# A change to a kernel

A Trainium2 kernel in raw Bass. Each change is traced through the code before it is run; then its result is given, and at the end why.

## The inputs

The reference program's inputs, by name, type and shape:

~~~text
L0_attn_x: float32 [2, 1024, 128]
L0_attn_time_mix_k: float32 [1, 1, 128]
L0_attn_time_mix_v: float32 [1, 1, 128]
L0_attn_time_mix_r: float32 [1, 1, 128]
L0_attn_time_decay: float32 [128]
L0_attn_time_first: float32 [128]
L0_attn_Wk: float32 [128, 128]
L0_attn_Wv: float32 [128, 128]
L0_attn_Wr: float32 [128, 128]
L0_attn_Wo: float32 [128, 128]
L0_ffn_Ws: float32 [128, 8]
L0_ffn_bs: float32 [8]
L0_ffn_Wg: float32 [8, 128, 344]
L0_ffn_Wu: float32 [8, 128, 344]
L0_ffn_Wd: float32 [8, 344, 128]
L1_attn_Wq: float32 [128, 128]
L1_attn_Wk: float32 [128, 128]
L1_attn_Wv: float32 [128, 128]
L1_attn_Wg: float32 [128, 128]
L1_attn_Wo: float32 [128, 128]
L1_attn_gn_w: float32 [128]
L1_attn_gn_b: float32 [128]
L1_ffn_rw1: float32 [128, 128]
L1_ffn_rb1: float32 [128]
L1_ffn_rw2: float32 [128, 8]
L1_ffn_rb2: float32 [8]
L1_ffn_we1: float32 [8, 128, 512]
L1_ffn_be1: float32 [8, 512]
L1_ffn_we2: float32 [8, 512, 128]
L1_ffn_be2: float32 [8, 128]
~~~

## The kernel

This version passes the check below. Parts that the changes do not touch are left out, as marked.

~~~python
from contextlib import ExitStack
import numpy as np
import concourse.bass as bass
from concourse import mybir
F32 = mybir.dt.float32
F32R = mybir.dt.float32r
BF16 = mybir.dt.bfloat16
I32 = mybir.dt.int32
ALU = mybir.AluOpType
ACT = mybir.ActivationFunctionType
AX = mybir.AxisListType
P = 128
NB, S = 2, 1024
T = NB * S
NT = S // P
HALF = 512
NH = S // HALF
HT = HALF // P
E, K = 8, 2
F0, F1 = 344, 512
CH = [-(-F0 // P), -(-F1 // P)]
W0, W1 = 2 * F0 + CH[0] * P, F1 + CH[1] * P
WE = [W0, W1]
WD = [2 * F0, F1]
KIND = {0: 0, 2: 0, 3: 1, 5: 1}
CALL = {0: 0, 2: 1, 3: 0, 5: 1}
SUB = {0: 0, 2: 1, 3: 2, 5: 3}
GRP = 4
NSB = GRP * -(-(K * S // P + E - 1) // GRP)
NS = NB * NSB
SKIP = NSB - (K * S // P + E - 1)
NG = NS // GRP
BODY = 2 * GRP
NR = NS // BODY
NEXT = {0: 1, 2: 3, 3: 4}
BESIDE = {0: "idx", 1: "te", 2: "weights", 4: "res0", 5: "res1"}
AHEAD = {"sum": 3, "centre": 4, "square": 5, "var": 6}
POOL_ADDS = [(0, 0), (2, 0), (3, 0), (3, 1), (5, 0)]
DVE_ADDS = [(0, 1), (2, 1), (5, 1)]
WARM = {"centred": 5, "guess": 12, "logits": 12, "count": 5}
HR = 4
LAG = 3
H, DH = 16, 8
NCH = S // P
EPS = 1e-5
BETWEEN = [(4, 1, {"sum": 3, "square": 4, "var": 4, "tr": NCH - 2}),
           (5, 0, {"square": 0, "var": 0, "tr": 1, "z": 2, "logits": 3, "pick": 4, "count": 4, "slots": 5, "tanh": 5})]
RSQRT_MAGIC = float(0x5F3759DF)
MIX, DECAY, FIRST, RB1 = 0, 3, 4, 5
WS = 6
BS = WS + 2 * E
NCOL = BS + 2 * E
K_ID, K_BLOCK, K_GQ, K_GK = (P * i for i in range(4))
K_TIE = 4 * P
K_SEG = K_TIE + E * E
K_ONE = K_SEG + E * NT
K_J = K_ONE + E
K_QMASK = K_J + NSB
K_G128 = K_QMASK + 4
K_QUAD = K_G128 + 1
K_PART = K_QUAD + 4
NCONST = K_PART + 3
B_TRI, B_ONE, B_SEL = 0, P, 2 * P
NBC = B_SEL + E * P
M_MIX, M_O, M_QK, M_VG, M_RO, M_R1 = 0, 3 * P, 4 * P, 8 * P, 10 * P, 11 * P
NSQ = 12 * P
NBIAS = F1 + P
class Steps:
    def __init__(self, sem, names):
        self.sem, self.names = sem, list(names)
    def done(self, rnd, name):
        return rnd * len(self.names) + (self.names.index(name) + 1)
def heads(ap, *sizes):
    if len(sizes) == 2:
        return ap.rearrange("p (a b) -> p a b", a=sizes[0])
    return ap.rearrange("p (a b c) -> p a b c", a=sizes[0], b=sizes[1])
def norm_round(f, b):
    return f * NB + b
def norm_slot(f, b):
    return b if f in KIND else 1
def build_block(nc, x_in, w0_in, w1_in, cols_in, sq_in, gn_in, const_in, bconst_in, bias_in, rope_in, decay_in, out):
    ctx = ExitStack()
    with ctx:
        def sb(name, shape, dt=F32):
            return ctx.enter_context(nc.sbuf_tensor(name, shape, dt))
        def sem(name):
            return ctx.enter_context(nc.semaphore(name))
        xs_dram = [nc.dram_tensor(f"slots_in{b}", [NSB * P, P], F32).ap() for b in range(NB)]
        ys_dram = [nc.dram_tensor(f"slots_out{b}", [NSB * P, P], F32).ap() for b in range(NB)]
        x = sb("x", [P, NB * NT, P])
        w = sb("w", [P, 2 * E * W0], F32R)
        colv = sb("colv", [P, NCOL])
        sq = sb("sq", [P, NSQ])
        const = sb("const", [P, NCONST])
        bconst = sb("bconst", [P, NBC], BF16)
        bparts = sb("bparts", [P, NBIAS], BF16)
        gn = sb("gn", [P, 2 * P])
        rope = sb("rope", [P, 2, NCH, DH])
        decay = sb("decay", [P, H * P])
        stat = sb("stat", [P, 4, NT])
        xn = sb("xn", [P, 2, NT, P])
        xnT = sb("xnT", [P, 1 + S])
        zT = sb("zT", [P, S])
        lg = sb("lg", [P, NT * E])
        beats = sb("beats", [P, 2, NT * E * E])
        rank = sb("rank", [P, NT * E])
        pick = sb("pick", [P, K, NT * E])
        sel = sb("sel", [P, NT * E], BF16)
        picked = sb("picked", [P, K, NT * E])
        two = sb("two", [P, K * NT])
        gap = sb("gap", [P, 2, NT])
        count = sb("count", [P, 5, E * NT])
        tiles_i = sb("tiles_i", [P, E], I32)
        tiles = sb("tiles", [P, 3, E])
        slot = sb("slot", [P, NT * E])
        ended = sb("ended", [P, NSB, E])
        owner = sb("owner", [P, NSB])
        cw = sb("cw", [P, NB, K, NT])
        idx = sb("idx", [P, NB, K * NT], I32)
        te = sb("te", [P, NS], I32)
        xs = sb("xs", [P, 2, GRP, P])
        xT_hi = sb("xT_hi", [P, 2, GRP * P], F32R)
        xT_lo = sb("xT_lo", [P, 2, GRP * P], F32R)
        gate = sb("gate", [P, 2, F0])
        h = sb("h", [P, 2, CH[1] * P])
        hT_hi = sb("hT_hi", [P, HR, CH[1] * P], F32R)
        hT_lo = sb("hT_lo", [P, HR, CH[1] * P], F32R)
        y_lo = sb("y_lo", [P, 2, 2, P])
        ys = sb("ys", [P, 2, GRP, P])
        yg = sb("yg", [P, K, NT, P])
        AR = 9344
        arena = sb("arena", [P, AR])
        cursor = [0]
        def carve(*shape):
            n = int(np.prod(shape))
            ap = arena[:, cursor[0]:cursor[0] + n]
            cursor[0] += n
            assert cursor[0] <= AR
            return heads(ap, *shape) if len(shape) > 1 else ap
        stage = [carve(E, W0)]
        start = yg[:, :, :, :].rearrange("p a b c -> p (a b c)")
        bconst_raw, bias_raw = start[:, 0:NBC], start[:, NBC:NBC + NBIAS]
        bias_part = start[:, 0:NBIAS // 2].bitcast(BF16)
        cursor[0] = 0
        stage.append(carve(E, W1))
        cursor[0] = 0
        rw_pp, rw_aa, rw_bb = (carve(1 + S) for _ in range(3))
        rw_ex = carve(NH, 4, HALF)
        rw_th = zT[:]
        rw_t = carve(HALF)
        rw_w = carve(6, P)
        rw_v = carve(5)
        cursor[0] = 0
        r_t1, r_t2 = (carve(2 * P) for _ in range(2))
        r_qk, r_qkg = (carve(2, 2 * P) for _ in range(2))
        r_v = carve(3, P)
        r_gate = carve(NCH, P)
        r_kT, r_qgT = carve(4, P), carve(P)
        r_qm = heads(beats[:, 0, :], 4, P)
        r_A = carve(2, H * P)
        r_kv, r_S = carve(P), carve(P)
        r_o = r_og = carve(NH, HALF)
        r_ogT = heads(r_A[:, 0, 0:S], NH, HALF)
        r_osq = beats[:, 1, :]
        r_st = carve(3, HT * H)
        r_mean = carve(HT * H)
        bank = [ctx.enter_context(nc.psum_tensor(f"bank{i}", [P, HALF], F32)) for i in range(8)]
# ... lines 168 to 195 left out
        NEWTON = [f"newton{i}{s}" for i in range(3) for s in "abcd"]
        SETUP = Steps(sem("setup"), ["bconst", "p1", "r1", "b1", "p2", "r2", "m2", "b2", "p3", "m3", "b3"])
        NORM = Steps(sem("nm_dve"), [f"{s}{i}" for s in ("sum", "cen", "var") for i in range(NH)]
                   + ["eps", "guess"] + NEWTON + [f"xn{i}" for i in range(NH)])
        NM_PE = Steps(sem("nm_pe"), [f"tr{i}" for i in range(NH)])
        NM_ACT = Steps(sem("nm_act"), [f"{s}{i}" for s in ("sq", "xnT") for i in range(NH)])
        ROUTE = ["lg", "gt", "eq", "tie", "beat", "rank", "sel", "pick0", "pick1", "picked", "two", "gap",
                 "cnt", "pre", "sum", "tile127", "tiles_i", "tiles", "end", "start", "before", "base", "slot", "mine",
                 "pos", "idx", "ended", "owner", "te", "w0", "w1"]
        RT_PE = [Steps(sem("rt0_pe"), ["logits", "count"]), Steps(sem("rt1_pe"), ["z0", "z1", "logits", "count"])]
        RT_ACT = [Steps(sem("rt0_act"), ["tanh"]), Steps(sem("rt1_act"), ["z0", "z1", "tanh"])]
        RT_DVE = [Steps(sem("rt0_dve"), ROUTE), Steps(sem("rt1_dve"), ROUTE + ["res0", "res1"])]
        ADDS = ["a0"] + [s for t in range(1, NT) for s in (f"a{t}", f"b{t - 1}")] + [f"b{NT - 1}"]
        ADD_DVE = Steps(sem("add_dve"), ADDS)
        ADD_POOL = Steps(sem("add_pool"), [f"{n}{s}_{i}" for i in range(NH) for n in "mx" for s in range(K)])
# ... lines 211 to 225 left out
        EX = [ExpertSems(0), ExpertSems(1)]
        RW_SET = Steps(sem("rw_set"), [f"omm{i}" for i in range(3)] + [f"w{i}" for i in range(6)]
                       + ["neg", "pp0", "aa0", "bb0"])
        RW_EXP = Steps(sem("rw_exp"), ["exp"])
        RW_EXPS = Steps(sem("rw_exps"), [f"exp{i}" for i in range(NH)])
        RW_PE = Steps(sem("rw_pe"), [f"{s}{i}" for s in "krv" for i in range(NH)])
        RW_INV = Steps(sem("rw_inv"), [f"{s}{i}" for s in ("ln", "inv") for i in range(NH)])
        RW_OUT = Steps(sem("rw_out"), [f"o{i}" for i in range(NH)])
        RW_POOL = Steps(sem("rw_pool"), [f"{s}{i}" for i in range(NH) for s in ("d1", "den")])
        RW_ACT = Steps(sem("rw_act"), [f"th{i}" for i in range(NH)])
        RW_DVE = Steps(sem("rw_dve"), [f"{s}{i}" for i in range(NH) for s in ("pp", "e1b", "e2b", "p", "e1", "e2")]
# ... lines 237 to 239 left out
        RW_ADD = Steps(sem("rw_add"), [f"x{i}" for i in range(NH)])
        RE_PE = Steps(sem("re_pe"), ["proj0", "tr0", "proj1"]
# ... lines 242 to 246 left out
        RO_PE = Steps(sem("ro_pe"), [s for i in range(NH) for s in (f"oT{i}", f"o{i}")])
        KT = [f"kT{{0}}_{q}" for q in range(4)] + ["qgT{0}"]
        RE_ACT = Steps(sem("re_act"), ["v0", "gate0"] + [s.format(0) for s in KT] + ["v1", "gate1"]
# ... lines 250 to 254 left out
        RO_ACT = Steps(sem("ro_act"), ["oc1", "sq1"] + [f"oT{i}" for i in range(NH)])
        GN = [["sum", "cen"], ["var", "eps", "guess"] + NEWTON, ["norm", "gw"], ["gb", "og"]]
        ROPE = ["t1_", "t2_", "qk", "qg", "kg"]
        RE_DVE = Steps(sem("re_dve"), [f"{s}0" for s in ROPE] + ["qm0"]
# ... lines 259 to 263 left out
        RO_DVE = Steps(sem("ro_dve"), [n + "_1" for part in GN for n in part] + [f"x{i}" for i in range(NH)])
        block = ctx.enter_context(nc.Block())
        def w_of(k, e, start, n):
            view = heads(w[:, 0:2 * E * WE[k]], E, 2 * WE[k])[:, bass.ds(e, 1), start:start + n]
            return view.rearrange("p a b -> p (a b)")
        def w_part(k, e, lo):
            own = w[:, 2 * e * WE[k]:2 * (e + 1) * WE[k]]
            down = own[:, 2 * WD[k]:].rearrange("p (c s d) -> p c s d", c=CH[k], s=2)[:, :, lo, :]
            return own[:, lo * WD[k]:(lo + 1) * WD[k]], down
        def w_raw(k, e):
            own = stage[k][:, e, :]
            return own[:, 0:WD[k]], heads(own[:, WD[k]:], CH[k], P)
        def group(slots, q):
            b, g = divmod(q, NG // NB)
            return slots[b].rearrange("(j p) d -> p j d", p=P)[:, g * GRP:(g + 1) * GRP, :]
        def transposed(f, b):
            return yg[:, 0, :, :].rearrange("p a b -> p (a b)") if (f, b) == (5, 0) else xnT[:, 1:1 + S]
        def compared(f, b):
            if (f, b) == (5, 0):
                half = yg[:, 1, :, :].rearrange("p a b -> p (a b)")
                return half[:, 0:NT * E * E], half[:, NT * E * E:2 * NT * E * E]
            return beats[:, 0, :], beats[:, 1, :]
        def squares(f):
            return beats[:, :, :].rearrange("p a b -> p (a b)") if f in (1, 2) else zT[:]
        def norm_views(f, b, i):
            rows = slice(b * NT + i * HT, b * NT + (i + 1) * HT)
            return (xn[:, norm_slot(f, b), i * HT:(i + 1) * HT, :], x[:, rows, :],
                    *(stat[:, a, i * HT:(i + 1) * HT] for a in range(4)))
        def per_token(ap):
            return ap.unsqueeze(2).to_broadcast([P, HT, P])
        def tiles_by(j):
            return 1 + SKIP if isinstance(j, int) and j == NS - 1 - SKIP else 1
        def expert_loop(eng, first, body, rest):
            first()
            body(0, True, False)
            with eng.Fori(1, NR - 1) as r:
                body(r, False, False)
            body(NR - 1, False, True)
            rest()
# ... lines 303 to 307 left out
            def load_x(b):
                rows = slice(b * NT, (b + 1) * NT)
                sp.dma_start(x[:, rows, :], x_in[:, rows, :]).then_inc(ld_x[b], 16)
            def zero(b):
                for q in range(b * NG // NB, (b + 1) * NG // NB):
                    sp.dma_start(group(xs_dram, q), ys[:, q % 2, :, :]).then_inc(st_zero[b], 16)
# ... lines 314 to 357 left out
            def after(steps, rnd, name):
                pe.wait_ge(steps.sem, steps.done(rnd, name))
            def keep_warm(n, to):
                for _ in range(n):
                    mm(to[:], bconst[:, 0:P], bconst[:, 0:HALF], start=True, stop=True)
            def norm(f, b, spare=None):
                if spare is not None:
                    after(NORM, norm_round(f, b), f"cen{NH - 1}")
                    keep_warm(WARM["centred"], spare)
                    after(NORM, norm_round(f, b), "guess")
                    keep_warm(WARM["guess"], spare)
                for i in range(NH):
                    norm_half(f, b, i, ntr[i])
            def norm_half(f, b, i, to):
                after(NORM, norm_round(f, b), f"xn{i}")
                for t in range(HT):
                    last = nc.tensor.transpose(to[:, t * P:(t + 1) * P], xn[:, norm_slot(f, b), i * HT + t, :], ident)
                last.then_inc(NM_PE.sem, 1)
            def route(f, b, spare=None, last=False):
                route_logits(f, b)
                if spare is not None:
                    keep_warm(WARM["logits"], spare)
                route_count(f, b, rbank)
                if last:
                    after(RT_DVE[KIND[f]], CALL[f] * NB + b, "gap")
                    keep_warm(WARM["count"], spare)
            def route_logits(f, b):
                if KIND[f] == 1:
                    after(NM_ACT, norm_round(f, b), f"xnT{NH - 1}")
                    for i in range(NH):
                        route_hidden(f, b, i, zbank[i])
                route_scores(f, b, rbank)
            def route_hidden(f, b, i, to):
                mm(to[:], sq[:, M_R1:M_R1 + P], transposed(f, b)[:, i * HALF:(i + 1) * HALF], start=True, stop=True)\
                    .then_inc(RT_PE[1].sem, 1)
            def route_scores(f, b, to):
                k = KIND[f]
                src = (xnT[:, 1:1 + S], zT)[k]
                for t in range(NT):
                    if k == 0 and t % HT == 0:
                        after(NM_ACT, norm_round(f, b), f"xnT{t // HT}")
                    elif t % HT == 0:
                        after(RT_ACT[1], CALL[f] * NB + b, f"z{t // HT}")
                    last = mm(to[:, t * E:(t + 1) * E], src[:, t * P:(t + 1) * P],
                              colv[:, WS + k * E:WS + (k + 1) * E], start=True, stop=True)
                last.then_inc(RT_PE[k].sem, 1)
            def route_count(f, b, to):
                k = KIND[f]
                after(RT_DVE[k], CALL[f] * NB + b, "sel")
                mm(to[:, 64:128], bconst[:, B_TRI:B_TRI + P], sel[:], start=True, stop=True)
                mm(to[:, 128:192], bconst[:, B_ONE:B_ONE + P], sel[:], start=True, stop=True).then_inc(RT_PE[k].sem, 1)
# ... lines 409 to 412 left out
                def load_owner(j, i):
                    pe.reg_load(owners[i % len(owners)], te[0:1, bass.ds(j, 1)])
                def owner_of(i):
                    return pe.snap(owners[i % len(owners)], min_val=0, max_val=E - 1)
                def transpose_in(q, i, passes):
                    pe.wait_ge(ld_xs[i], 16 * (SUB[f] * NR + passes))
                    for t in range(GRP):
                        last = nc.tensor.transpose(xT[:, t * P:(t + 1) * P], xs[:, i, t, :], ident)
                    last.then_inc(ex.xT_ready, 1)
# ... lines 422 to 440 left out
                def transpose_h(j, i):
                    pe.wait_ge(ex.h_done, v0 + (j + 1 + 2))
                    pe.wait_ge(ex.lo_ready, v0 + (j + 1))
                    for c in range(ch):
                        last = nc.tensor.transpose(hT[i % 2][:, c * P:(c + 1) * P], h[:, i % 2, c * P:(c + 1) * P], ident)
                    last.then_inc(ex.hT_ready, tiles_by(j))
# ... lines 447 to 461 left out
                def first():
                    after(RT_DVE[k], CALL[f] * NB, "te")
                    after(RT_DVE[k], CALL[f] * NB + NB - 1, "pre")
                    if CALL[f] == 0:
                        pe.wait_ge(split_lo, 2 * (k + 1) * E)
                    load_owner(0, 0)
                    load_owner(1, 1)
                    transpose_in(0, 0, 1)
# ... lines 470 to 487 left out
                def rest():
                    for i in range(LAG - SKIP):
                        project_down(NS - LAG + i, BODY - LAG + i, owner_of(BODY - LAG + i), (NS - LAG + i) // 2)
# ... lines 491 to 505 left out
            def rwkv_out(b):
                for i in range(NH):
                    after(RW_DVE, b, f"rwkv{i}")
                    for t in range(HT):
                        last = mm(bank[6 + i][:, t * P:(t + 1) * P], rw_ex[:, i, 0, t * P:(t + 1) * P], sq[:, M_O:M_O + P],
                                  start=True, stop=True)
                    last.then_inc(RW_OUT.sem, 1)
            o = bank[7]
            def project(b, c):
                xt = xnT[:, 1 + c * P:1 + (c + 1) * P]
                if c >= 1:
                    after(RE_DVE, b, f"t2_{c - 1}")
                    after(RE_ACT, b, f"gate{c - 1}")
                if c >= 2:
                    after(RE_DVE, b, f"kvm{c - 2}")
                mm(bank[0][:], xt, sq[:, M_QK:M_QK + 4 * P], start=True, stop=True)
                mm(bank[1][:, 0:2 * P], xt, sq[:, M_VG:M_VG + 2 * P], start=True, stop=True).then_inc(RE_PE.sem, 1)
            def transpose(b, c):
                after(RE_DVE, b, f"kg{c}")
                for j, src in enumerate((r_qk[:, c % 2, 0:P], r_qk[:, c % 2, P:2 * P], r_qkg[:, c % 2, 0:P])):
                    last = nc.tensor.transpose(bank[2][:, j * P:(j + 1) * P], src, ident)
                last.then_inc(RE_PE.sem, 1)
            def within(b, c, q):
                after(RE_DVE, b, f"A{c}_{q}")
                for hd in range(4 * q, 4 * q + 4):
                    at = (c % HT) * P + hd * DH
                    last = mm(o[:, at:at + DH], r_A[:, c % 2, hd * P:(hd + 1) * P],
                              r_v[:, c % 3, hd * DH:(hd + 1) * DH],
                              start=False, stop=(hd == H - 1), skip_group_check=True)
                last.then_inc(RE_PE.sem, 1)
            def retention_start(b):
                after(NM_ACT, norm_round(4, b), f"xnT{NH - 1}")
                if b:
                    after(RE_DVE, b - 1, f"kvm{NCH - 1}")
                project(b, 0)
                transpose(b, 0)
                project(b, 1)
# ... lines 543 to 589 left out
            def between_left(b, c):
                f_next, b_next, at = BETWEEN[b]
                if c == at["tr"]:
                    after(NM_ACT, norm_round(f_next, b_next), f"xnT{NH - 1}")
                v = CALL.get(f_next, 0) * NB + b_next
                if c == at.get("z"):
                    after(RT_ACT[1], v, f"z{NH - 1}")
                if c == at.get("logits"):
                    after(RT_DVE[1], v, "lg")
                if c == at.get("count"):
                    after(RT_DVE[1], v, "pre")
# ... lines 601 to 660 left out
        def _(act):
            def after(steps, rnd, name):
                act.wait_ge(steps.sem, steps.done(rnd, name))
            def run(dst, src, func, steps, **kw):
                nc.scalar.activation(dst, src, func, **kw).then_inc(steps.sem, 1)
            def split_weights(k, es):
                for e in es:
                    act.wait_ge(ld_w[e], 16 * (k + 1))
                    for dst, src in zip(w_part(k, e, 0), w_raw(k, e)):
                        nc.scalar.activation(dst, src, ACT.Copy).then_inc(split_hi, 1)
            def norm(f, b):
                norm_squares(f, b)
                norm_copy(f, b)
            def norm_squares(f, b):
                for i in range(NH):
                    after(NORM, norm_round(f, b), f"cen{i}")
                    centred = xn[:, norm_slot(f, b), i * HT:(i + 1) * HT, :]
                    run(heads(squares(f)[:, i * HALF:(i + 1) * HALF], HT, P), centred, ACT.Square, NM_ACT)
            def norm_copy(f, b):
                for i in range(NH):
                    norm_copy_half(f, b, i, ntr[i])
            def norm_copy_half(f, b, i, src):
                after(NM_PE, norm_round(f, b), f"tr{i}")
                run(transposed(f, b)[:, i * HALF:(i + 1) * HALF], src[:], ACT.Copy, NM_ACT)
            def route(f, b):
                route_hidden(f, b)
                route_weights(f, b)
            def route_hidden(f, b):
                if KIND[f] == 1:
                    for i in range(NH):
                        route_hidden_half(f, b, i, zbank[i])
            def route_hidden_half(f, b, i, src):
                after(RT_PE[1], CALL[f] * NB + b, f"z{i}")
                run(zT[:, i * HALF:(i + 1) * HALF], src[:], ACT.Silu, RT_ACT[1], bias=colv[:, RB1:RB1 + 1])
            def route_weights(f, b):
                k = KIND[f]
                v = CALL[f] * NB + b
                after(RT_DVE[k], v, "gap")
                run(gap[:, 1, :], gap[:, 0, :], ACT.Tanh, RT_ACT[k], scale=0.5)
            def experts(f):
# ... lines 701 to 703 left out
                def split_x(q, i):
                    act.wait_ge(ex.xT_ready, vq + (q + 1))
                    nc.scalar.activation(xT_hi[:, i, :], xT[:], ACT.Copy).then_inc(ex.xhi_ready, 1)
                def silu(j, i):
                    act.wait_ge(ex.up_ready, v0 + (j + 1))
                    if k == 0:
                        nc.scalar.activation(gate[:, i % 2, :], up[2 * (i % 2)][:, 0:F0], ACT.Silu).then_inc(ex.gate_ready, tiles_by(j))
                    else:
                        act.wait_ge(ex.hT_ready, v0 + (j + 1))
                        nc.scalar.activation(h[:, i % 2, :], up[2 * (i % 2)][:], ACT.Silu).then_inc(ex.h_done, tiles_by(j))
                def split_h(j, i):
                    act.wait_ge(ex.hT_ready, v0 + (j + 1 + 2))
                    act.wait_ge(ex.down_done, v0 + (j + 1))
                    nc.scalar.activation(hT_hi[:, i % HR, 0:ch * P], hT[i % 2][:, 0:ch * P], ACT.Copy).then_inc(ex.hi_ready, tiles_by(j))
                def copy_y(pair, i):
                    act.wait_ge(ex.down_done, v0 + (2 * pair + 2 + HR))
                    y = ybank[:].rearrange("p (t s d) -> p t s d", t=2, s=2)
                    nc.scalar.activation(y_lo[:, i, :, :], y[:, :, 1, :], ACT.Copy).then_inc(ex.y_lo_copied, 1)
                def first():
                    split_x(0, 0)
                def body(r, is_first, is_last):
                    for i in range(BODY):
# ... lines 726 to 729 left out
                        if not is_last or i < BODY - SKIP:
                            silu(j, i)
                        if is_last and i == AHEAD["square"] and f in NEXT:
                            norm_squares(NEXT[f], 0)
                        if t == 2 and not (is_last and i > GRP):
# ... lines 735 to 737 left out
                def rest():
                    for m in range(2):
                        copy_y(NS // 2 - 2 + m, m)
                expert_loop(act, first, body, rest)
            def rwkv_exp(b, i):
                after(RW_DVE, b, f"e2{i}")
                ex = rw_ex[:, i, :, :].rearrange("p a b -> p (a b)")
                run(ex, ex, ACT.Exp, RW_EXPS)
            def rwkv_inverse(b):
                for i in range(NH):
                    after(RW_POOL, b, f"den{i}")
                    after(RW_DVE, b, f"n2{i}")
                    run(rw_ex[:, i, 3, :], rw_ex[:, i, 1, :], ACT.Ln, RW_INV)
                for i in range(NH):
                    after(RW_INV, b, f"ln{i}")
                    run(rw_ex[:, i, 3, :], rw_ex[:, i, 3, :], ACT.Exp, RW_INV, scale=-1.0)
            def rwkv_gate(b):
                if b:
                    after(RW_DVE, b - 1, f"rwkv{NH - 1}")
                for i in range(NH):
                    after(RW_PE, b, f"r{i}")
                    run(rw_th[:, i * HALF:(i + 1) * HALF], bank[4 + i][:], ACT.Tanh, RW_ACT, scale=0.5)
            def copy_v(b, c):
                after(RE_PE, b, f"proj{c}")
                if c >= 3:
                    after(RE_PE, b, f"out{c - 3}_3")
                if b and c % HT == 0:
                    after((RE_DVE, RO_DVE)[c // HT], b - 1, f"og_{c // HT}")
                run(r_v[:, c % 3, :], bank[1][:, 0:P], ACT.Copy, RE_ACT)
                run(r_gate[:, c, :], bank[1][:, P:2 * P], ACT.Silu, RE_ACT)
            def copy_T(b, c):
                after(RE_PE, b, f"tr{c}")
                for q in range(4):
                    run(r_kT[:, q, :], bank[2][:, P:2 * P], ACT.Copy, RE_ACT, scale=const[:, K_QUAD + q:K_QUAD + q + 1])
                run(r_qgT, bank[2][:, 2 * P:3 * P], ACT.Copy, RE_ACT)
            def copy_o(b, i):
                after(RE_PE, b, f"out{i * HT + HT - 1}_3")
                run(r_o[:, i, :], bank[7][:], ACT.Copy, (RE_ACT, RO_ACT)[i])
            def square(b, i):
                after((RE_DVE, RO_DVE)[i], b, f"cen_{i}")
                run(r_osq, r_o[:, i, :], ACT.Square, (RE_ACT, RO_ACT)[i])
            def retention_start(b):
                copy_v(b, 0)
                copy_T(b, 0)
                copy_v(b, 1)
            def retention(b):
                for c in range(NCH):
                    if c == HT:
                        copy_o(b, 0)
                    if c + 1 < NCH:
                        copy_T(b, c + 1)
                    if c + 2 < NCH:
                        copy_v(b, c + 2)
                    if c == HT:
                        square(b, 0)
                    between(b, c)
                copy_o(b, 1)
            def between(b, c):
                f_next, b_next, at = BETWEEN[b]
                if c == at["square"]:
                    norm_squares(f_next, b_next)
                if c == at["tr"]:
                    norm_copy(f_next, b_next)
                if c == at.get("z"):
                    for i in range(NH):
                        route_hidden_half(f_next, b_next, i, ntr[i])
                if c == at.get("tanh"):
                    route_weights(f_next, b_next)
            def retention_end(b):
                square(b, 1)
                for i in range(NH):
                    after(RO_PE, b, f"oT{i}")
                    run(r_ogT[:, i, :], bank[3][:], ACT.Copy, RO_ACT)
# ... lines 811 to 856 left out
        def _(pool):
# ... lines 858 to 860 left out
            def after(steps, rnd, name):
                pool.wait_ge(steps.sem, steps.done(rnd, name))
            def bias_setup():
                def step(ins):
                    ins.then_inc(SETUP.sem, 1)
# ... lines 866 to 887 left out
                def step(ins):
                    ins.then_inc(RW_SET.sem, 1)
# ... lines 890 to 903 left out
            def offset(b, s, t):
                return bass.IndirectOffsetOnAxis(idx[:, b, s * NT + t:s * NT + t + 1], 0)
            def scatter_row(f, b):
                after(RT_DVE[KIND[f]], CALL[f] * NB + b, "idx")
                if f == 0:
                    pool.wait_ge(st_zero[b], 16 * NG // NB)
                for s in range(K):
                    for t in range(NT):
                        pool.indirect_dma_start(xs_dram[b], offset(b, s, t), xn[:, norm_slot(f, b), t, :], None)\
                            .then_inc(scatter, 16)
                pool.wait_ge(scatter, 16 * K * NT * (NB * SUB[f] + b + 1))
                pool.sem_inc(scattered, 1)
            def gather_row(f, b):
                n = NB * SUB[f] + b
                for i in range(2):
                    pool.wait_ge(EX[KIND[f]].st_ys[i], 16 * (CALL[f] * NG // 2 + (b + 1) * NG // NB // 2 + 1))
                if n:
                    pool.wait_ge(added, n)
                for t in range(NT):
                    for s in range(K):
                        pool.indirect_dma_start(yg[:, s, t, :], None, ys_dram[b], offset(b, s, t)).then_inc(gathered[t], 16)
# ... lines 925 to 942 left out
            def norm(f, b):
                n = norm_round(f, b)
                var, y, t = (stat[:, a, :] for a in range(1, 4))
                def step(ins):
                    ins.then_inc(NORM.sem, 1)
                last = "guess"
                for i in range(3):
                    after(NORM, n, last)
                    step(nc.gpsimd.tensor_tensor(t, y, y, ALU.mult))
                    after(NORM, n, f"newton{i}a")
                    step(nc.gpsimd.tensor_tensor(t, t, var, ALU.mult))
                    after(NORM, n, f"newton{i}b")
                    step(nc.gpsimd.tensor_scalar(t, t, -0.5, 1.5, ALU.mult, ALU.add))
                    after(NORM, n, f"newton{i}c")
                    step(nc.gpsimd.tensor_tensor(y, y, t, ALU.mult))
                    last = f"newton{i}d"
                after(NORM, n, last)
                for i in range(NH):
                    dst, _, _, _, root, _ = norm_views(f, b, i)
                    step(nc.gpsimd.tensor_tensor(dst, dst, per_token(root), ALU.mult))
            def rwkv_denominators(b):
                for i in range(NH):
                    den, e1, e2 = (rw_ex[:, i, a, :] for a in range(1, 4))
                    after(RW_DVE, b, f"bb{i}")
                    nc.gpsimd.tensor_tensor(den, e1, rw_bb[:, i * HALF:(i + 1) * HALF], ALU.mult).then_inc(RW_POOL.sem, 1)
                    after(RW_POOL, b, f"d1{i}")
                    nc.gpsimd.tensor_tensor(den, den, e2, ALU.add).then_inc(RW_POOL.sem, 1)
            bias_setup()
            scatter_row(0, 0)
            scatter_row(0, 1)
            rwkv_setup()
            gather_row(0, 0)
            add(0, 0)
            gather_row(0, 1)
            rwkv_denominators(0)
            norm(2, 0)
            rwkv_denominators(1)
            scatter_row(2, 0)
            scatter_row(2, 1)
            gather_row(2, 0)
            add(2, 0)
            gather_row(2, 1)
            scatter_row(3, 0)
            scatter_row(3, 1)
            gather_row(3, 0)
            add(3, 0)
            gather_row(3, 1)
            add(3, 1)
            norm(4, 1)
            norm(5, 0)
            scatter_row(5, 0)
            scatter_row(5, 1)
            gather_row(5, 0)
            add(5, 0)
            gather_row(5, 1)
        @block.vector
        def _(dve):
            V = nc.vector
            def after(steps, rnd, name):
                dve.wait_ge(steps.sem, steps.done(rnd, name))
            def split_weights(k, es):
                for e in es:
                    for i, (dst, src, hi) in enumerate(zip(w_part(k, e, 1), w_raw(k, e), w_part(k, e, 0))):
                        dve.wait_ge(split_hi, 2 * (k * E + e) + i + 1)
                        V.tensor_tensor(dst, src, hi.bitcast(F32), ALU.subtract).then_inc(split_lo, 1)
            def rsqrt_guess(steps, r, var, y, tag=""):
                after(steps, r, "eps" + tag)
                V.tensor_scalar(y.bitcast(I32), var.bitcast(I32), -0.5, RSQRT_MAGIC, ALU.mult, ALU.add).then_inc(steps.sem, 1)
            def newton(steps, r, var, y, t, tag=""):
                last = "guess"
                for i in range(3):
                    after(steps, r, last + tag)
                    V.scalar_tensor_tensor(t, y, -0.5, y, ALU.mult, ALU.mult).then_inc(steps.sem, 1)
                    after(steps, r, f"newton{i}a{tag}")
                    V.tensor_tensor(t, t, var, ALU.mult).then_inc(steps.sem, 1)
                    after(steps, r, f"newton{i}b{tag}")
                    V.scalar_tensor_tensor(y, t, 1.5, y, ALU.add, ALU.mult).then_inc(steps.sem, 2)
                    last = f"newton{i}d"
                after(steps, r, last + tag)
            def norm(f, b):
                norm_centred(f, b)
                norm_vars(f, b)
                norm_scaled(f, b)
            def norm_centred(f, b):
                for i in range(NH):
                    norm_sum(f, b, i)
                for i in range(NH):
                    norm_centre(f, b, i)
            def norm_scaled(f, b):
                norm_root(f, b)
                for i in range(NH):
                    norm_scale(f, b, i)
            def norm_vars(f, b):
                for i in range(NH):
                    norm_var(f, b, i)
            def norm_centre(f, b, i):
                n = norm_round(f, b)
                after(NORM, n, f"sum{NH - 1}")
                if n:
                    after(NM_PE, n - 1, f"tr{NH - 1}")
                if f > 0:
                    dve.wait_ge(scattered, NB * (max(SUB[g] for g in KIND if g < f)) + norm_slot(f, b) + 1)
                dst, src, total, _, _, _ = norm_views(f, b, i)
                V.scalar_tensor_tensor(dst, per_token(total), -1.0 / P, src, ALU.mult, ALU.add).then_inc(NORM.sem, 1)
            def norm_root(f, b):
                newton(NORM, norm_round(f, b), stat[:, 1, :], stat[:, 2, :], stat[:, 3, :])
            def norm_scale(f, b, i):
                after(NORM, norm_round(f, b), f"newton2d")
                dst, _, _, _, y, _ = norm_views(f, b, i)
                V.tensor_tensor(dst, dst, per_token(y), ALU.mult).then_inc(NORM.sem, 1)
            def norm_sum(f, b, i):
                n = norm_round(f, b)
                if f - 1 in KIND:
                    dve.wait_ge(added, NB * SUB[f - 1] + b + 1)
                if n:
                    after(NORM, n - 1, f"xn{NH - 1}")
                _, src, total, _, _, _ = norm_views(f, b, i)
                V.tensor_reduce(total, src, AX.X, ALU.add).then_inc(NORM.sem, 1)
            def norm_var(f, b, i):
                n = norm_round(f, b)
                after(NM_ACT, n, f"sq{i}")
                var = norm_views(f, b, i)[3]
                V.tensor_reduce(var, heads(squares(f)[:, i * HALF:(i + 1) * HALF], HT, P), AX.X, ALU.add).then_inc(NORM.sem, 1)
                if i == NH - 1:
                    after(NORM, n, f"var{i}")
                    V.tensor_scalar(stat[:, 1, :], stat[:, 1, :], 1.0 / P, EPS, ALU.mult, ALU.add).then_inc(NORM.sem, 1)
                    rsqrt_guess(NORM, n, stat[:, 1, :], stat[:, 2, :])
            def route_residual(f, b):
                for i in range(NH):
                    route_part(f, b, rbank, f"res{i}")
            def route_pick(f, b, src):
                for part in ("gt", "eq", "tie", "beat", "rank", "sel"):
                    route_part(f, b, src, part)
                route_part(f, b, src, "two")
            def route_slots(f, b, src):
                for part in ("cnt", "tiles", "end", "slot", "idx", "te"):
                    route_part(f, b, src, part)
            def route_second(f):
                route_pick(f, 1, rbank)
                for part in ("cnt", "tiles", "end", "slot"):
                    route_part(f, 1, rbank, part)
            def ahead(f, i):
                if f in NEXT:
                    for half in range(NH):
                        if i == AHEAD["sum"]:
                            norm_sum(NEXT[f], 0, half)
                        if i == AHEAD["centre"]:
                            norm_centre(NEXT[f], 0, half)
                        if i == AHEAD["var"]:
                            norm_var(NEXT[f], 0, half)
            def route_part(f, b, src, part):
                k = KIND[f]
                v = CALL[f] * NB + b
                n = norm_round(f, b)
                R = RT_DVE[k]
                gt, eq = compared(f, b)
                cnt, total, earlier, base, ahead = (count[:, i, :] for i in range(5))
                def step(ins):
                    ins.then_inc(R.sem, 1)
                if part in ("res0", "res1"):
                    i = int(part[3])
                    after(NORM, n, f"xn{NH - 1}")
                    normed, row, _, _, _, _ = norm_views(f, b, i)
                    step(V.scalar_tensor_tensor(row, normed, 0.5, row, ALU.mult, ALU.add))
                elif part == "gt":
                    after(RT_PE[k], v, "logits")
                    bias = colv[:, BS + k * E:BS + (k + 1) * E].unsqueeze(1).to_broadcast([P, NT, E])
                    step(V.tensor_tensor(heads(lg[:], NT, E), heads(src[:, 0:NT * E], NT, E), bias, ALU.add))
                    after(R, v, "lg")
                    one = heads(lg[:], NT, E).unsqueeze(3).to_broadcast([P, NT, E, E])
                    other = heads(lg[:], NT, E).unsqueeze(2).to_broadcast([P, NT, E, E])
                    step(V.tensor_tensor(heads(gt, NT, E, E), other, one, ALU.is_gt))
                elif part == "eq":
                    one = heads(lg[:], NT, E).unsqueeze(3).to_broadcast([P, NT, E, E])
                    other = heads(lg[:], NT, E).unsqueeze(2).to_broadcast([P, NT, E, E])
                    step(V.tensor_tensor(heads(eq, NT, E, E), other, one, ALU.is_equal))
                elif part == "tie":
                    after(R, v, "eq")
                    tie = const[:, K_TIE:K_TIE + E * E].unsqueeze(1).to_broadcast([P, NT, E * E])
                    step(V.tensor_tensor(heads(eq, NT, E * E), heads(eq, NT, E * E), tie, ALU.mult))
                elif part == "beat":
                    after(R, v, "tie")
                    step(V.tensor_tensor(gt, gt, eq, ALU.add))
                elif part == "rank":
                    after(R, v, "beat")
                    step(V.tensor_reduce(rank[:], gt.rearrange("p (a b) -> p a b", b=E), AX.X, ALU.add))
                elif part == "sel":
                    after(R, v, "rank")
                    step(V.tensor_scalar(sel[:], rank[:], 1.5, None, ALU.is_lt))
                    step(V.tensor_scalar(pick[:, 0, :], rank[:], 0.0, None, ALU.is_equal))
                    step(V.tensor_scalar(pick[:, 1, :], rank[:], 1.0, None, ALU.is_equal))
                elif part == "two":
                    after(R, v, "pick1")
                    step(V.tensor_tensor(picked[:, :, :], pick[:, :, :], lg[:].unsqueeze(1).to_broadcast([P, K, NT * E]),
                                         ALU.mult))
                    after(R, v, "picked")
                    step(V.tensor_reduce(two[:], picked[:, :, :].rearrange("p s (t e) -> p (s t) e", e=E), AX.X, ALU.add))
                    after(R, v, "two")
                    step(V.tensor_tensor(gap[:, 0, :], two[:, 0:NT], two[:, NT:2 * NT], ALU.subtract))
                elif part == "cnt":
                    after(RT_PE[k], v, "count")
                    step(V.tensor_copy(heads(cnt, E, NT), src[:, 128:192].rearrange("p (t e) -> p e t", e=E)))
                    step(V.tensor_copy(ahead, src[:, 64:128]))
                    after(R, v, "pre")
                    step(V.tensor_tensor_scan(total, const[:, K_SEG:K_SEG + E * NT], cnt, 0.0, ALU.mult, ALU.add))
                elif part == "tiles":
                    after(R, v, "sum")
                    step(V.tensor_scalar(tiles_i[:], heads(total, E, NT)[:, :, NT - 1], float(P - 1), None, ALU.add))
                    after(R, v, "tile127")
                    step(V.tensor_scalar(tiles_i[:], tiles_i[:], 7, None, ALU.logical_shift_right))
                    after(R, v, "tiles_i")
                    step(V.tensor_copy(tiles[:, 0, :], tiles_i[:]))
                elif part == "end":
                    after(R, v, "tiles")
                    step(V.tensor_tensor_scan(tiles[:, 1, :], const[:, K_ONE:K_ONE + E], tiles[:, 0, :], 0.0,
                                              ALU.mult, ALU.add))
                    after(R, v, "end")
                    step(V.tensor_tensor(tiles[:, 2, :], tiles[:, 1, :], tiles[:, 0, :], ALU.subtract))
                    step(V.tensor_tensor(earlier, total, cnt, ALU.subtract))
                elif part == "slot":
                    after(R, v, "before")
                    step(V.scalar_tensor_tensor(heads(base, E, NT), tiles[:, 2, :].unsqueeze(2).to_broadcast([P, E, NT]),
                                                float(P), heads(earlier, E, NT), ALU.mult, ALU.add))
                    after(R, v, "base")
                    step(V.tensor_tensor(heads(slot[:], NT, E), base.rearrange("p (e t) -> p t e", t=NT),
                                         heads(ahead, NT, E), ALU.add))
                    after(R, v, "slot")
                    step(V.tensor_tensor(picked[:, :, :], pick[:, :, :], slot[:].unsqueeze(1).to_broadcast([P, K, NT * E]),
                                         ALU.mult))
                elif part == "idx":
                    after(R, v, "mine")
                    step(V.tensor_reduce(two[:], picked[:, :, :].rearrange("p s (t e) -> p (s t) e", e=E), AX.X, ALU.add))
                    after(R, v, "pos")
                    step(V.tensor_copy(idx[:, b, :], two[:]))
                elif part == "te":
                    j = const[:, K_J:K_J + NSB].unsqueeze(2).to_broadcast([P, NSB, E])
                    step(V.tensor_tensor(ended[:, :, :], j, tiles[:, 1, :].unsqueeze(1).to_broadcast([P, NSB, E]), ALU.is_ge))
                    after(R, v, "ended")
                    step(V.tensor_reduce(owner[:], ended[:, :, :], AX.X, ALU.add))
                    after(R, v, "owner")
                    step(V.tensor_scalar(te[:, b * NSB:(b + 1) * NSB], owner[:], float(E - 1), None, ALU.min))
                elif part == "weights":
                    after(RT_ACT[k], v, "tanh")
                    for s, sign in enumerate((0.25, -0.25)):
                        step(V.tensor_scalar(cw[:, b, s, :], gap[:, 1, :], sign, 0.25, ALU.mult, ALU.add))
            def experts(f):
                k = KIND[f]
                ex, ch = EX[k], CH[k]
                v0, vq = CALL[f] * NS, CALL[f] * NG
                def split_x(q, i):
                    dve.wait_ge(ex.xhi_ready, vq + (q + 1))
                    V.tensor_tensor(xT_lo[:, i, :], xT[:], xT_hi[:, i, :].bitcast(F32), ALU.subtract).then_inc(ex.xlo_ready, 1)
                def product(j, i):
                    dve.wait_ge(ex.gate_ready, v0 + (j + 1))
                    dve.wait_ge(ex.hT_ready, v0 + (j + 1))
                    V.tensor_tensor(h[:, i % 2, 0:F0], gate[:, i % 2, :], up[2 * (i % 2) + 1][:, 0:F0], ALU.mult)\
                        .then_inc(ex.h_done, tiles_by(j))
                def split_h(j, i):
                    dve.wait_ge(ex.hi_ready, v0 + (j + 1))
                    V.tensor_tensor(hT_lo[:, i % HR, 0:ch * P], hT[i % 2][:, 0:ch * P], hT_hi[:, i % HR, 0:ch * P].bitcast(F32),
                                    ALU.subtract).then_inc(ex.lo_ready, tiles_by(j))
                def sum_y(pair, turn, i):
                    dve.wait_ge(ex.y_lo_copied, v0 // 2 + (pair + 1))
                    if i % 2 == 0:
                        dve.wait_ge(ex.st_ys[i // 2], 16 * (vq // 2 + (turn + 1)))
                    y = ybank[:].rearrange("p (t s d) -> p t s d", t=2, s=2)
                    V.tensor_tensor(ys[:, i // 2, i % 2 * 2:(i % 2 + 1) * 2, :], y[:, :, 0, :], y_lo[:, i % 2, :, :], ALU.add)\
                        .then_inc(ex.y_copied, 1)
                def first():
                    split_x(0, 0)
                def body(r, is_first, is_last):
                    for i in range(BODY):
                        j = r * BODY + i
                        m = (i - 5) // 2
                        if i % 2 and (not is_first or m >= 0):
                            sum_y(r * (BODY // 2) + m, r + m // GRP, m % GRP)
                        if k == 0 and (not is_last or i < BODY - SKIP):
                            product(j, i)
                        if i % GRP == 2 and not (is_last and i > GRP):
# ... lines 1222 to 1228 left out
                def rest():
                    for m in range(2):
                        sum_y(NS // 2 - 2 + m, NR - 1, 2 + m)
# ... lines 1232 to 1234 left out
                def add(s, t):
                    row = x[:, b * NT + t, :]
                    V.scalar_tensor_tensor(row, yg[:, s, t, :], cw[:, b, s, t:t + 1], row, ALU.mult, ALU.add)\
                        .then_inc(ADD_DVE.sem, 1)
# ... lines 1239 to 1250 left out
            def rwkv_halves(buf, i):
                s = i * HALF
                return buf[:, s:s + HALF], buf[:, s + 1:s + 1 + HALF], buf[:, s:s + 1]
            def rwkv_step(ins):
                ins.then_inc(RW_DVE.sem, 1)
# ... lines 1256 to 1294 left out
            def rwkv_out(b, i):
                step = rwkv_step
                wkv, den, rec, inv = (rw_ex[:, i, a, :] for a in range(4))
                after(RW_INV, b, f"inv{i}")
                step(V.tensor_tensor(rec, den, inv, ALU.mult))
                after(RW_DVE, b, f"dr{i}")
                step(V.scalar_tensor_tensor(rec, rec, -2.0, inv, ALU.add, ALU.mult))
                after(RW_DVE, b, f"rec{i}")
                step(V.tensor_tensor(wkv, wkv, rec, ALU.mult))
                after(RW_DVE, b, f"wkv{i}")
                after(RW_ACT, b, f"th{i}")
                step(V.scalar_tensor_tensor(wkv, rw_th[:, i * HALF:(i + 1) * HALF], 1.0, wkv, ALU.add, ALU.mult))
            def rwkv_add(b):
                def step(ins):
                    ins.then_inc(RW_ADD.sem, 1)
                for i in range(NH):
                    after(RW_OUT, b, f"o{i}")
                    rows = slice(b * NT + i * HT, b * NT + (i + 1) * HT)
                    step(V.scalar_tensor_tensor(x[:, rows, :], heads(bank[6 + i][:], HT, P), -0.5, x[:, rows, :],
                                                ALU.mult, ALU.add))
                after(RW_ADD, b, f"x{NH - 1}")
                dve.sem_inc(mixed, 1)
            def re_step(ins):
                ins.then_inc(RE_DVE.sem, 1)
# ... lines 1319 to 1331 left out
            def mask(b, c):
                after(RE_ACT, b, f"qgT{c}")
                re_step(V.tensor_tensor(r_qm, bank[2][:, 0:P].unsqueeze(1).to_broadcast([P, 4, P]),
                                        const[:, K_QMASK:K_QMASK + 4].unsqueeze(2).to_broadcast([P, 4, P]), ALU.mult))
            def head_norm(b, i, part):
                tag = f"_{i}"
                D, A = ((RE_DVE, RE_ACT), (RO_DVE, RO_ACT))[i]
                o, og = heads(r_o[:, i, :], HT * H, DH), heads(r_og[:, i, :], HT * H, DH)
                og_t = heads(r_og[:, i, :], HT, P)
                def step(ins):
                    ins.then_inc(D.sem, 1)
                def per_head(ap):
                    return ap.unsqueeze(2).to_broadcast([P, HT * H, DH])
                var, y, t = (r_st[:, a, :] for a in range(3))
                if part == 0:
                    after(A, b, f"oc{i}")
                    step(V.tensor_reduce(r_mean, o, AX.X, ALU.add))
                    after(D, b, "sum" + tag)
                    step(V.scalar_tensor_tensor(o, per_head(r_mean), -1.0 / DH, o, ALU.mult, ALU.add))
                elif part == 1:
                    after(A, b, f"sq{i}")
                    step(V.tensor_reduce(var, heads(r_osq, HT * H, DH), AX.X, ALU.add))
                    after(D, b, "var" + tag)
                    step(V.tensor_scalar(var, var, 1.0 / DH, EPS, ALU.mult, ALU.add))
                    rsqrt_guess(D, b, var, y, tag)
                    newton(D, b, var, y, t, tag)
                elif part == 2:
                    step(V.tensor_tensor(og, o, per_head(y), ALU.mult))
# ... lines 1360 to 1366 left out
            def retention_start(b):
                V.memset(r_S, 0.0).then_inc(ret_zero, 1)
                rotate(b, 0)
                mask(b, 0)
            def between(b, c):
                f_next, b_next, at = BETWEEN[b]
                if c == at.get("sum"):
                    norm_centred(f_next, b_next)
                if c == at["var"]:
                    norm_vars(f_next, b_next)
            def between_first(b, c):
                f_next, b_next, at = BETWEEN[b]
                if c == at.get("pick"):
                    route_pick(f_next, b_next, ntr[1])
                if c == at.get("slots"):
                    route_slots(f_next, b_next, ntr[1])
# ... lines 1383 to 1403 left out
            def head_norm_end(b):
                for part in range(4):
                    head_norm(b, 1, part)
            def retention_end(b):
                for i in range(NH):
                    after(RO_PE, b, f"o{i}")
                    rows = slice(b * NT + i * HT, b * NT + (i + 1) * HT)
                    V.tensor_tensor(x[:, rows, :], x[:, rows, :], heads(bank[5 + i][:], HT, P), ALU.add)\
                        .then_inc(RO_DVE.sem, 1)
                after(RO_DVE, b, f"x{NH - 1}")
                dve.sem_inc(mixed, 1)
# ... lines 1415 to 1485 left out
def constants():
# ... lines 1487 to 1496 left out
    const[:, K_SEG:K_SEG + E * NT] = np.tile(np.arange(NT) > 0, E)
# ... lines 1498 to 1518 left out
def down_rows(w, chunks):
    e, f, d = w.shape
    full = np.zeros((e, chunks * P, d), w.dtype)
    full[:, :f] = w
    return full.reshape(e, chunks, P, d).transpose(0, 2, 1, 3).reshape(e, P, chunks * d)
def kernel(**inputs):
# ... lines 1525 to 1537 left out
    wq, wk = a["L1_attn_Wq"], a["L1_attn_Wk"]
    square = np.concatenate(
        [a["L0_attn_Wk"].T, a["L0_attn_Wv"].T, a["L0_attn_Wr"].T, a["L0_attn_Wo"].T,
         wq.T, wk.T, wq[swapped].T, wk[swapped].T, a["L1_attn_Wv"].T, a["L1_attn_Wg"].T, a["L1_attn_Wo"].T,
# ... lines 1542 to 1546 left out
    const, bconst, decay, rope = constants()
    arrays = {"x": x, "w0": w0, "w1": w1, "vectors": vectors, "square": square, "gn": gn, "const": const,
              "bconst": bconst, "bias": bias, "rope": rope, "decay": decay}
    arrays = {f"in_{k}": np.ascontiguousarray(v) for k, v in arrays.items()}
    nc = bacc.Bacc("TRN2", target_bir_lowering=False, num_devices=1)
    aps = [nc.dram_tensor(k, v.shape, mybir.dt.from_np(v.dtype), kind="ExternalInput").ap() for k, v in arrays.items()]
    out = nc.dram_tensor("out", (P, NB * NT, P), F32, kind="ExternalOutput").ap()
# ... lines 1554 to 1557 left out
~~~

## The check

Each version is built for the chip and then run in the instruction-level simulator with its race detector on. The run must end, and the outputs must be finite and agree with the reference within bounds. A version can fail by a data race, a semaphore race, a deadlock, NaN or inf, wrong values, a read of memory that it has not written, or a refusal by the build. The simulator fills memory that was never written with NaN and refuses most reads of bytes that still belong to an earlier tile.

## Change 1, to the kernel above

~~~diff
--- before.py
+++ after.py
@@ -34,7 +34,7 @@
 NR = NS // BODY
 NEXT = {0: 1, 2: 3, 3: 4}
 BESIDE = {0: "idx", 1: "te", 2: "weights", 4: "res0", 5: "res1"}
-AHEAD = {"sum": 3, "centre": 4, "square": 5, "var": 6}
+AHEAD = {"sum": (1, 1), "centre": (2, 3), "square": 4, "var": (4, 5)}
 POOL_ADDS = [(0, 0), (2, 0), (3, 0), (3, 1), (5, 0)]
 DVE_ADDS = [(0, 1), (2, 1), (5, 1)]
 WARM = {"centred": 5, "guess": 12, "logits": 12, "count": 5}
@@ -1084,11 +1084,11 @@
             def ahead(f, i):
                 if f in NEXT:
                     for half in range(NH):
-                        if i == AHEAD["sum"]:
+                        if i == AHEAD["sum"][half]:
                             norm_sum(NEXT[f], 0, half)
-                        if i == AHEAD["centre"]:
+                        if i == AHEAD["centre"][half]:
                             norm_centre(NEXT[f], 0, half)
-                        if i == AHEAD["var"]:
+                        if i == AHEAD["var"][half]:
                             norm_var(NEXT[f], 0, half)
             def route_part(f, b, src, part):
                 k = KIND[f]
~~~

### Trace

1. The diff, hunk by hunk.
 - `AHEAD`: "sum" goes from 3 to (1, 1), "centre" from 4 to (2, 3), "square" from 5 to 4, and "var" from 6 to (4, 5).
 - `ahead`: the three comparisons index by `half`. They emit `norm_sum`, `norm_centre` and `norm_var` on VectorE, touching `x`, `xn`, `stat`, `beats`/`zT` and the semaphores of NORM and NM_ACT. ScalarE reads "square" as a plain integer, `i == AHEAD["square"]`, which still holds. No bank or shape changes.

2. Constants: K*S/P = 16, 16+7 = 23, so NSB = 24, NS = 48, SKIP = 1, NG = 12, BODY = 8 and NR = 6. The last body covers slots 40 to 47. Slot 44 is i=4.

3. Does the NORM count still match its names? NORM lists sum0, sum1, cen0, cen1, var0, var1, eps. The new trips emit i=1: sum0, sum1; i=2: cen0; i=3: cen1; i=4: var0; i=5: var1, eps, guess. The sequence is the same. For f=0 the round is norm_round(1,0) = 2, for f=2 it is 6, for f=3 it is 8. `after(NORM, n - 1, f"xn{NH - 1}")` stands in front of each sum, so no earlier round's increments mix in. Closed.

4. Can sum at i=1 read `x` before Pool has added row 0? `dve.wait_ge(added, NB * SUB[f - 1] + b + 1)` gives 1 for f=0, 3 for f=2 and 5 for f=3. The guard travels with the read, inside `norm_sum`.

5. Can that earlier wait block for ever? Pool's `gather_row(f, 0)` waits for st_ys of 16*(CALL*6 + 3 + 1), which matches `sum_y`'s turn+1 convention with three stores per parity, that is groups 0 to 5. Their last pairs are 10 and 11. `sum_y(r * (BODY // 2) + m, ...)` with r=3 gives pair 10 at i=1 and pair 11 at i=3. Row 0 is therefore summed two rounds before r=5. The printed Pool order puts `add(f, 0)` right after that gather, with no wait on row 1's outputs. The body of Pool's `add` is left out, but nothing printed ties it to late slots. No cycle appears.

6. Does cen0 at i=2 overwrite `xn` while a scatter reads it? The scattered thresholds are 0+1+1 = 2 for f=1, 2+0+1 = 3 for f=3 and 4+1+1 = 6 for f=4. Those cover the slots written (1, 0, 1). `after(NM_PE, n - 1, f"tr{NH - 1}")` covers the transposes. cen1 at i=3 still waits for sum1 through `after(NORM, n, f"sum{NH - 1}")`, and the wait also covers the read of `total` after its write. Closed for both halves.

7. Squares: ScalarE at i=4 waits cen0, then cen1, which VectorE issues at i=2 and i=3. The target is `beats` for f=1 and `zT` for f=3 and f=4. Earlier VectorE reads of `beats` precede cen in its FIFO. The old PE reads of `zT` precede the logits that VectorE has consumed. For f=3, `rw_th` in `zT` was read before the mixing finished. The cen wait carries these orders.

8. Var0 and square now share i=4; is there a cycle? VectorE's var0 waits `sq0`. ScalarE emits `silu(j, i)` and then `norm_squares` directly. With k=0, `product(44)` on VectorE already waits gate_ready for silu(44), and it is printed ahead of the left-out lines holding `ahead`. So var0 adds only the squares, which need cen0 and cen1 from earlier trips.

9. With k=1 (f=3) there is no product. silu(44) waits up_ready 45 and `hT_ready` v0+45, which by the +2 base means transpose_h(42). That one waits `lo_ready` v0+43, by the same base split_h(40). Input group 11 was split at i=2, since `i % GRP == 2`. Could PE or ScalarE need VectorE's split_h of trip 4 first? Its slot number and PE's body are left out. With LAG = 3, the down projection beside slot 44 is slot 41, needing split_h(41). A split_h lagging by one or two slots has issued 41 by i=3. No printed line closes the cycle; a small risk stays.

10. Var1 at i=5 waits sq1, issued by ScalarE at i=4, before anything of its trip 5. eps then waits `var1` on the ordered NORM count, so both halves of `stat[:, 1, :]` are complete. Is a half of `beats`/`zT` read early by var0? `after(NM_ACT, n, f"sq{i}")` is per half, and its slice is the same half.

11. The call site of `ahead` is left out. The old table needed it at i = 3, 4, 6; the new one needs 1, 2, 3, 4, 5. The function takes `i` and filters itself, so a call on every trip of the last body is the natural reading, but it is unseen.

12. Weighing: no data guard was removed, and the increment order is unchanged. The riskiest new access is the sum of `x` at i=1, closed by the wait on `added`. The riskiest new wait is var0 on sq0 within one trip, supported by squares following silu and by both centres coming earlier. The forecast is a pass, with a hang through left-out lines as the remaining chance.

Verdict before the run: it passes the check (chance of passing: 88 in 100).

### Result

The version passed the check.

## Why change 1 passed

A near version deadlocked:

~~~text
DeadlockException: Deadlock detected!
simulate(): machine quiescent with 7 timeline(s) still parked — deadlock:
  Core 0: SP waits for DVE, DVE waits for PL, PL waits for SP.
  The program has branches, so an instruction said to be still to come may never run.
  Core 0: SP is stuck at I-140 (DMACopy, kernel.py:336): k0_y_copied (Sem160) is 20 and must be >= 21. DVE I-11910 (TensorTensor, kernel.py:1209) would add 1, but comes 4 instructions after I-11904, where DVE is stuck; 16 more instructions would add to it.
[cut]
~~~

From that version to this one:

~~~diff
--- before.py
+++ after.py
@@ -35,5 +35,5 @@
 NEXT = {0: 1, 2: 3, 3: 4}
 BESIDE = {0: "idx", 1: "te", 2: "weights", 4: "res0", 5: "res1"}
-AHEAD = {"sum": (1, 2), "centre": (2, 3), "square": 3, "var": (4, 5)}
+AHEAD = {"sum": (1, 1), "centre": (2, 3), "square": 4, "var": (4, 5)}
 POOL_ADDS = [(0, 0), (2, 0), (3, 0), (3, 1), (5, 0)]
 DVE_ADDS = [(0, 1), (2, 1), (5, 1)]
~~~

The easiest place to break is the emission order inside `ahead`. Each half's centring waits for both sums: `after(NORM, n, f"sum{NH - 1}")`. VectorE is in-order, so sum1 must be emitted before cen0. With "sum" (1, 1) and "centre" (2, 3), both sums go out at i=1 and cen0 at i=2, so the wait can be met.

In the near version sum1 and cen0 shared i=2. The loop `for half in range(NH)` takes half 0 first: it emits cen0, then sum1 for half 1. cen0 waits for an increment that stands behind it on its own queue.

The message fits i=2 of the last body. Sixteen more adding instructions, besides I-11910, remain: 4 in this call after the i=3 `sum_y`, and 12 in the f=2 call. The printed value 20 is the 19 sums issued plus, likely, one initial increment. The message does not name VectorE's semaphore. It likely names Pool because Pool's `norm` also increments NORM, while Pool likely waits in `gather_row(0, 1)` for SP's stores.

The move of "square" from 3 to 4 is not needed to explain this. That move alone was not run. The deciding rule comes from the code's wait, with the Trainium skill's strict FIFO for VectorE.

On a chip. No chip run of this version is shown, and a pass in the simulator leaves that open.

The trace in hindsight. Step 3 decided it: it lists sum0 and sum1 at i=1 before cen0 at i=2. Step 6 quotes the deciding wait but applies it to "cen1 at i=3". The tighter case is cen0, and step 12 ranks the sum of `x` at i=1, guarded by the `added` wait, as the riskiest access instead, so the self-wait that an inner loop over halves can create was never named as a risk. Steps 5, 9 and 11 rested partly on left-out lines: Pool's `add`, the lag of `split_h`, and the call site of `ahead`. The pass settles that no hang arises there in the simulated run and that the new trips give correct results.

To carry over. When per-half steps are moved between trips of a software pipeline, write out the order the inner half loop emits on the in-order engine, and check that no half's step waits for another half's step emitted later in the same trip.
